# A change to a kernel

A Trainium2 kernel in raw Bass. Each change is traced through the code before it is run; then its result is given, and at the end why.

## The inputs

From the reference program:

~~~python
kernel_name = 'mk_flamingo_gated_d1_seqx_r4_fe80a8'
~~~

The reference program's inputs, by name, type and shape:

~~~text
x: float32 [32, 112, 256]
ctx_1024: float32 [32, 375, 256]
mask_BxS2_bk0: bool [32, 375]
g_xattn: float32 [1]
g_ffn: float32 [1]
L0_xattn_kv_gate: float32 []
L0_xattn_gamma_media: float32 [256]
L0_xattn_beta_media: float32 [256]
L0_xattn_gamma_lat: float32 [256]
L0_xattn_beta_lat: float32 [256]
L0_xattn_Wq: float32 [256, 512]
L0_xattn_Wk: float32 [256, 512]
L0_xattn_Wv: float32 [256, 512]
L0_xattn_Wout: float32 [512, 256]
L0_ffn_conf_w: float32 [8, 256]
L0_ffn_conf_b: float32 [8]
L0_ffn_gate_w: float32 [8, 1024, 256]
L0_ffn_up_w: float32 [8, 1024, 256]
L0_ffn_down_w: float32 [8, 256, 1024]
L0_ffn_wealth: float32 [8]
~~~

## The kernel

This version passes the check below. Parts that the changes do not touch are left out, as marked.

~~~python
from contextlib import ExitStack
import concourse.bass as bass
from concourse import mybir
F32 = mybir.dt.float32
F32R = mybir.dt.float32r
F16 = mybir.dt.float16
I32 = mybir.dt.int32
U8 = mybir.dt.uint8
ALU = mybir.AluOpType
ACT = mybir.ActivationFunctionType
AX = mybir.AxisListType
P = 128
B, S, D = 32, 112, 256
SC = 375
CJ, CP = 3, 125
KD = D // P
H, DH = 8, 64
INNER = H * DH
MB = INNER // P
NK = SC + S + 1
QC = NK
TC = NK + S
KC = 4
KR = NK // KC
E, I = 8, 1024
IB = I // P
SCALE = DH ** -0.5
EPS = 1e-5
NEG = -1e30
PQ, PZ, PK, PV_, NPIECE = 0, 2, 4, 4 + MB, 4 + MB + KC
PRO = 2 + NPIECE
QB = MB // 2
SLOT_PIECES = {0: [PQ, PQ + 1], 2: [PK, PK + 1], 3: [PK + 2], 4: [PK + 3, PV_], 5: [PV_ + 1], 6: [PV_ + 2], 7: [PV_ + 3]}
SLOTS = 3
LN_MAX = D ** 0.5
V_TOP = 2.0 ** 13
P_TOP = 2.0 ** 12
TOK = B * S
PAIRS = B // 2
CAP = TOK + P
NT = (2 * TOK + E * (P - 1)) // P
XROWS = E * CAP + P
XW = D + 2
WCOL = 3 * KD * I
WG, WU, WD = 0, KD * I, 2 * KD * I
WPB = B // E
WCH = WCOL // WPB
WLD = 6
RCHAIN = 26
CHOOSE_AT = {2: (2, 2, 1), 3: (2, 2, 1), 4: (2, 1, 1)}
def build(nc, x, ctxt, mask, scal, lnw, wqkv, wout, confw, confbw, wffn, out):
    xs = nc.dram_tensor("routed_rows", (XROWS, XW), F32).ap()
    wsp = nc.dram_tensor("split_experts", (E, P, 2, WCOL), F32).ap()
    ctx = ExitStack()
    with ctx:
        def sem(name):
            return ctx.enter_context(nc.semaphore(name))
        def sb(name, shape, dt, stack=ctx):
            return stack.enter_context(nc.sbuf_tensor(name, shape, dt))
        def psum(name, shape, stack):
            return stack.enter_context(nc.psum_tensor(name, shape, F32))
# ... lines 62 to 65 left out
        counts = sb("counts", [S, E], F32)
        turn = sb("turn", [1, 64], F32)
        before = sb("before", [1, E, E], F32)
        nt_i = sb("nt_i", [1, E], I32)
        nt_f = sb("nt_f", [1, E], F32)
        nt_cum = sb("nt_cum", [1, E, E], F32)
        tile_end = sb("tile_end", [1, E], F32)
        tile_end_i = sb("tile_end_i", [1, E], I32)
        pad_row_f = sb("pad_row_f", [1, E], F32)
        pad_row_i = sb("pad_row_i", [1, E], I32)
        past = sb("past", [1, 64, E], F32)
        jump = sb("jump", [1, E], F32)
        past_jump = sb("past_jump", [1, 64, E], F32)
        t_exp = sb("t_exp", [1, 64], F32)
        t_row = sb("t_row", [1, 64], F32)
        t_exp_i = sb("t_exp_i", [1, 64], I32)
        t_row_i = sb("t_row_i", [1, 64], I32)
        reg_off = sb("reg_off", [1, E], F32)
        padrows = sb("padrows", [P, XW], F32)
        pa = ExitStack()
        kT, v, qT = [None, None], [None, None], [None, None]
        kT[0] = sb("kT0", [P, 2, MB, NK], F32R, pa)
# ... lines 88 to 110 left out
        first_pref = sb("first_pref", [S, E], F32, pa)
# ... lines 112 to 169 left out
        W2 = sb("W2", [P, SLOTS, 2, WCOL], F32R, pb)
# ... lines 171 to 195 left out
        s_sim, s_max, s_exp, s_pt = sem("s_sim"), sem("s_max"), sem("s_exp"), sem("s_pt")
        s_pthi, s_ptlo, s_pv = sem("s_pthi"), sem("s_ptlo"), sem("s_pv")
        s_rinv, s_ao, s_aot, s_aohi, s_aolo, s_y, s_x1 = [sem(n) for n in (
            "s_rinv", "s_ao", "s_aot", "s_aohi", "s_aolo", "s_y", "s_x1")]
        s_bn1, s_mv1, s_rch1, s_rs1, s_z2, s_z2t, s_z2c, s_logit, s_lg = [sem(n) for n in (
            "s_bn1", "s_mv1", "s_rch1", "s_rs1", "s_z2", "s_z2t", "s_z2c", "s_logit", "s_lg")]
        s_rexp, s_route, s_oh, s_gexp, s_rank, s_slots, s_zcopy, s_scat = [sem(n) for n in (
            "s_rexp", "s_route", "s_oh", "s_gexp", "s_rank", "s_slots", "s_zcopy", "s_scat")]
        s_wst, s_whi, s_wlo, s_wput = sem("s_wst"), sem("s_whi"), sem("s_wlo"), sem("s_wput")
        s_padr, s_tab, s_tabch, s_padw, s_wld2 = [sem(n) for n in ("s_padr", "s_tab", "s_tabch", "s_padw", "s_wld2")]
        s_xt = [sem(f"s_xt{i}") for i in range(4)]
        s_xtp, s_xthi, s_xtlo, s_gu, s_silu, s_act = [sem(n) for n in (
            "s_xtp", "s_xthi", "s_xtlo", "s_gu", "s_silu", "s_act")]
        s_at, s_athi, s_atlo, s_down, s_yw, s_add = [sem(n) for n in (
            "s_at", "s_athi", "s_atlo", "s_down", "s_yw", "s_add")]
        def need(eng, semaphore, count):
            if not isinstance(count, int) or count > 0:
                eng.wait_ge(semaphore, count)
        def apart(eng):
            eng.sem_inc(s_carry, 1)
        def holds(b, lo, hi):
            return lo <= b <= hi if isinstance(b, int) else True
        def seq(b, n):
            if isinstance(b, int) and b > B - 3 and n >= PK:
                n -= KD
            return b * NPIECE + (PRO + n)
        def zseq(b, k):
            return k if isinstance(b, int) and b == 0 else seq(b - 2, PZ + k)
        def put_pads(eng, experts):
            for e in experts:
                r = eng.value_load(pad_row_i[0:1, e:e + 1], min_val=0, max_val=E * CAP - P)
                eng.dma_start(xs[bass.ds(r, P), :], padrows[:, :]).then_inc(s_padw, 16)
        block = ctx.enter_context(nc.Block())
        @block.sync
        def _(sp):
            def load_rows(b, p):
                need(sp, s_z, b - 1)
                apart(sp)
                bb = bass.ds(b, 1)
                sp.dma_start(xc[p][:, :, :], ctxt[bb, :, :].rearrange("a (p j) d -> (a p) j d", j=CJ)).then_inc(s_xc[p], 16)
                sp.dma_start(xl[p][:, :], x[bb, :, :].rearrange("a s d -> (a s) d")).then_inc(s_xc[p], 16)
            def load_mask(b, p):
                need(sp, s_madd, b - 1)
                apart(sp)
                sp.dma_start(mraw[p][:, :], mask[bass.ds(b, 1), :].to_broadcast([S, SC])).then_inc(s_mask[p], 16)
            def load_residual(b, p):
                need(sp, s_x1, b - 1)
                apart(sp)
                sp.dma_start(xres[p][:, :], x[bass.ds(b, 1), :, :].rearrange("a s d -> (a s) d")).then_inc(s_xres[p], 16)
            def store_x1(b, p):
                sp.wait_ge(s_x1, b + 1)
                apart(sp)
                sp.dma_start(out[bass.ds(b * S, S), :], x1[p][:, :]).then_inc(s_x1st[p], 16)
            def stage_weights(e, q):
                sp.wait_ge(s_wready, 1)
                need(sp, s_wlo, e * WPB + q)
                apart(sp)
                sp.dma_start(wstage, wffn[bass.ds(e, 1), :, q * WCH:(q + 1) * WCH].rearrange("a p c -> (a p) c")).then_inc(s_wst, 16)
            def put_weights(e, q):
                sp.wait_ge(s_wlo, e * WPB + q + 1)
                apart(sp)
                sp.dma_start(wsp[bass.ds(e, 1), :, :, q * WCH:(q + 1) * WCH].rearrange("a p h c -> (a p) h c"),
                             wparts[:, :, :].bitcast(F32)).then_inc(s_wput, 16)
            def turn_of(b, g, k):
                p = k % 2
                if holds(b, 0, B - 1):
                    load_rows(b, p)
                if holds(b, 1, B):
                    load_mask(b - 1, 1 - p)
                if holds(b, 4, B + 3):
                    load_residual(b - 4, p)
                if holds(b, 5, B + 4):
                    store_x1(b - 5, 1 - p)
                if holds(b, 4, B + 3):
                    put_weights(g - 1, k)
                if holds(b, 3, B + 2):
                    stage_weights(g if k == WPB - 1 else g - 1, (k + 1) % WPB)
            for b in range(2 * WPB):
                turn_of(b, b // WPB, b % WPB)
            with sp.Fori(2, E) as g:
                for k in range(WPB):
                    turn_of(g * WPB + k, g, k)
            for b in range(B, B + 4):
                turn_of(b, b // WPB, b % WPB)
            def load_expert(e):
                step_ = WCOL // WLD
                for c in range(WLD):
                    need(sp, s_wld2, 16 * (e * WLD + c))
                    sp.dma_start(W2[:, e % SLOTS, :, c * step_:(c + 1) * step_].bitcast(F32),
                                 wsp[e, :, :, c * step_:(c + 1) * step_]).then_inc(s_wld2, 16)
            sp.wait_ge(s_wput, 16 * B)
            sp.wait_ge(s_pv, H * (B - 1))
            sp.wait_ge(s_plo, seq(B - 2, NPIECE))
            load_expert(0)
            turn_of(B + 4, E + 1, 0)
            sp.wait_ge(s_padr, 1)
            put_pads(sp, range(0, E // 2))
            sp.wait_ge(s_pv, H * B)
            load_expert(1)
            sp.wait_ge(s_tab, 1)
            sp.wait_ge(s_scat, 64 * PAIRS)
            sp.wait_ge(s_x1st[0], 16 * PAIRS)
            sp.wait_ge(s_x1st[1], 16 * PAIRS)
            load_expert(2)
            for e in range(SLOTS, E):
                last = sp.value_load(tile_end_i[0:1, e - SLOTS:e - SLOTS + 1], min_val=0, max_val=NT)
                sp.wait_ge(s_down, last + 1)
                apart(sp)
                load_expert(e)
            sp.wait_ge(s_wld2, 16 * WLD * E)
        @block.gpsimd
        def _(pool):
            nc.gpsimd.memset(ident[:, :], 0.0).then_inc(s_ident, 1)
            nc.gpsimd.memset(ones[:, :], 1.0).then_inc(s_ident, 1)
            nc.gpsimd.memset(minus_half[:, :], -0.5)
            for i in range(2):
                nc.gpsimd.memset(pT[i][:, :, :, :].rearrange("p a k s -> p (a k s)").bitcast(F32), 0.0)
            nc.gpsimd.memset(mv[:, :, :], 1.0)
            nc.gpsimd.memset(zT[:, :, NK - 1:NK], 0.0)
# ... lines 315 to 327 left out
            pool.wait_ge(s_dconst, 1)
            pool.dma_start(xs[E * CAP:E * CAP + P, :], padrows[:, :]).then_inc(s_pad0, 16)
            pool.dma_start(out[TOK:TOK + P, :], padrows[:, 0:D]).then_inc(s_pad0, 16)
            def rstd(b):
                chain = [0]
                def link(ins):
                    chain[0] += 1
                    ins.then_inc(s_rch, 1)
                    pool.wait_ge(s_rch, b * 5 + chain[0])
                    apart(pool)
                pool.wait_ge(s_mv, b + 1)
                need(pool, s_z, b)
                apart(pool)
                link(nc.gpsimd.tensor_scalar(rs_t[:, :], mv[:, :, 1], EPS, None, ALU.add))
                link(nc.gpsimd.tensor_tensor(rs[:, :], rs_t[:, :], minus_half[:, :], ALU.pow))
                lat = rs[:, 3:4]
                link(nc.gpsimd.tensor_tensor(rs_t[:, 0:1], mv[:, 3, 1:2], lat, ALU.mult))
                link(nc.gpsimd.tensor_scalar(rs_t[:, 1:2], rs_t[:, 0:1], lat, EPS, ALU.mult, ALU.add))
                link(nc.gpsimd.tensor_tensor(rs_t[:, 2:3], rs_t[:, 1:2], minus_half[:, 0:1], ALU.pow))
                nc.gpsimd.tensor_tensor(lat, lat, rs_t[:, 2:3], ALU.mult).then_inc(s_rstd, 1)
            def rows_lo(b, p):
                pool.wait_ge(s_zhi, b + 1)
                apart(pool)
                nc.gpsimd.tensor_tensor(zTs[p][:, 1, :, :], zT[:, :, :], zTs[p][:, 0, :, :].bitcast(F32), ALU.subtract).then_inc(s_zsplit, 1)
            def mask_bias(b, p):
                pool.wait_ge(s_mask[p], load_count(b, p, 16))
                need(pool, s_max, H * (b - 1))
                apart(pool)
                nc.gpsimd.tensor_scalar(madd[p][:, 0:SC].rearrange("q (j r) -> q j r", j=CJ),
                                        mraw[p][:, :].rearrange("q (r j) -> q j r", j=CJ),
                                        NEG, None, ALU.mult).then_inc(s_madd, 1)
            def rstd1(b):
                pool.wait_ge(s_mv1, b + 1)
                apart(pool)
                nc.gpsimd.tensor_scalar(rs1[:, 0:1], mv1[:, 1:2], EPS, None, ALU.add).then_inc(s_rch1, 1)
                pool.wait_ge(s_rch1, b + 1)
                apart(pool)
                nc.gpsimd.tensor_tensor(rs1[:, 1:2], rs1[:, 0:1], minus_half[0:S, 0:1], ALU.pow).then_inc(s_rs1, 1)
            def split_weights(b):
                pool.wait_ge(s_wst, 16 * (b + 1) if isinstance(b, int) else b * 16 + 16)
                need(pool, s_wput, b * 16)
                apart(pool)
                nc.gpsimd.tensor_copy(wparts[:, 0, :], wstage).then_inc(s_whi, 1)
                pool.wait_ge(s_whi, b + 1)
                apart(pool)
                nc.gpsimd.tensor_tensor(wparts[:, 1, :], wstage, wparts[:, 0, :].bitcast(F32), ALU.subtract).then_inc(s_wlo, 1)
            def copy_rows(b, p, pair):
                pool.wait_ge(s_z2, b + 1)
                need(pool, s_scat, pair * 64)
                apart(pool)
                nc.gpsimd.tensor_copy(zrow[:, p, 0, 0:D], z2[p][:, :])
                nc.gpsimd.tensor_copy(zrow[:, p, 1, 0:D], z2[p][:, :]).then_inc(s_zcopy, 1)
            def scatter(pair):
                pool.wait_ge(s_slots, pair + 1)
                pool.wait_ge(s_zcopy, pair * 2 + 2)
                apart(pool)
                for p in range(2):
                    for c in range(2):
                        pool.indirect_dma_start(xs[:, :], bass.IndirectOffsetOnAxis(ap=slot_i[:, c, p:p + 1], axis=0),
                                                zrow[:, p, c, :], None).then_inc(s_scat, 16)
            def load_count(b, p, step):
                return (b // 2 + 1) * step if isinstance(b, int) else (b - p) * (step // 2) + step
            def body(b, p, j=None):
                tail_pair = (b - 1) // 2 if isinstance(b, int) else (j - 1 if p == 0 else j)
                if isinstance(b, int) and b == B - 1:
                    split_weights(b)
                if holds(b, 0, B - 2):
                    mask_bias(b + 1, 1 - p)
                if holds(b, 0, B - 3):
                    rows_lo(b + 2, p)
                if holds(b, 0, B - 4):
                    rstd(b + 3)
                if holds(b, 1, B):
                    rstd1(b - 1)
                if holds(b, 0, B - 2):
                    split_weights(b)
                if p == 1 and holds(b, 3, B + 1):
                    scatter((b - 3) // 2 if isinstance(b, int) else j - 1)
                if holds(b, 1, B):
                    copy_rows(b - 1, 1 - p, tail_pair)
            mask_bias(0, 0)
            rstd(0)
            rows_lo(0, 0)
            rstd(1)
            rows_lo(1, 1)
# ... lines 413 to 420 left out
            def load_tile(t, k):
                row = pool.value_load(t_row_i[0:1, t:t + 1] if isinstance(t, int) else t_row_i[0:1, bass.ds(t, 1)],
                                      min_val=0, max_val=E * CAP)
                pool.dma_start(xt[k][:, :], xs[bass.ds(row, P), :]).then_inc(s_xt[k], 16)
            def add_tile(t, k):
                pool.wait_ge(s_yw, t + 1)
                apart(pool)
                pool.indirect_dma_start(out[:, :], bass.IndirectOffsetOnAxis(ap=xt[k][:, D:D + 1].bitcast(I32), axis=0),
                                        ysb[k % 2][:, :], None, compute_op=ALU.add).then_inc(s_add, 16)
            def step(t, k):
                if holds(t, 2, NT):
                    pool.wait_ge(s_add, t * 16 - 16)
                    apart(pool)
                if holds(t, 0, NT - 3):
                    load_tile(t + 2, (k + 2) % 4)
                if holds(t, 1, NT):
                    add_tile(t - 1, (k - 1) % 4)
            pool.wait_ge(s_tab, 1)
            pool.wait_ge(s_scat, 64 * PAIRS)
            pool.wait_ge(s_padw, 16 * E)
            pool.wait_ge(s_pad0, 32)
            load_tile(0, 0)
            load_tile(1, 1)
            pool.wait_ge(s_x1st[0], 16 * PAIRS)
            pool.wait_ge(s_x1st[1], 16 * PAIRS)
            for t in range(3):
                step(t, t % 4)
# ... lines 448 to 450 left out
            for t in range(59, NT + 1):
                step(t, t % 4)
            pool.wait_ge(s_add, 16 * NT)
        @block.scalar
        def _(act):
            for i in range(3):
                act.dma_start(wr[:, i, :], wqkv[i, :, :]).then_inc(s_wld, 16)
            act.dma_start(wr[:, 3, :], wout[:, :]).then_inc(s_wld, 16)
            act.dma_start(scal_sb[:, :], scal[0:1, :].to_broadcast([P, 3])).then_inc(s_cld, 16)
            act.dma_start(lnv[:, :, :], lnw[:, :, :]).then_inc(s_cld, 16)
            act.dma_start(confT[:, :, :], confw[:, :, :]).then_inc(s_cld, 16)
            act.dma_start(confb[:, :, :].rearrange("p a e -> p (a e)"), confbw[0:1, :].to_broadcast([S, 2 * E])).then_inc(s_cld, 16)
            act.wait_ge(s_cld, 64)
            nc.scalar.activation(gates[:, :], scal_sb[:, 0:2], ACT.Tanh).then_inc(s_gate, 1)
# ... lines 465 to 469 left out
            def rows_out(b):
                need(act, s_zsplit, b)
                for k in range(KD):
                    act.wait_ge(s_piece, zseq(b, k) + 1)
                    nc.scalar.activation(zT[:, k, 0:SC], fP[k][:, 0:SC], ACT.Identity,
                                         bias=lnv[:, 1, k:k + 1], scale=lnv[:, 0, k:k + 1]).then_inc(s_phi, 1)
            def rows_hi(b, p):
                act.wait_ge(s_plo, zseq(b, KD - 1) + 1)
                nc.scalar.activation(zTs[p][:, 0, :, :], zT[:, :, :], ACT.Copy).then_inc(s_zhi, 1)
# ... lines 479 to 488 left out
            def exps(b, p, h):
                n = b * H + h
                act.wait_ge(s_max, n + 1)
                need(act, s_pt, n - 1)
                nc.scalar.activation(pr[h % 2][:, :], ms[h % 2][:, :], ACT.Exp, bias=nmax[p][:, h:h + 1], scale=-1.0,
                                     accum_out=rsum[p][:, h:h + 1]).then_inc(s_exp, 1)
            def probs_hi(b, h):
                n = b * H + h
                act.wait_ge(s_pt, n + 1)
                need(act, s_pv, n - 1)
                nc.scalar.activation(pT[h % 2][:, 0, :, 0:S], ptP[h % 2][0:KR, :, 0:S], ACT.Copy, scale=P_TOP).then_inc(s_pthi, 1)
            def heads_out_hi(b):
                act.wait_ge(s_aot, b + 1)
                nc.scalar.activation(aoT[:, 0, :, :], aoT_P, ACT.Copy).then_inc(s_aohi, 1)
            def norm2_out(b):
                act.wait_ge(s_z2t, b + 1)
                nc.scalar.activation(z2T[:, :, :], z2T_P, ACT.Copy).then_inc(s_z2c, 1)
            def route_exps(pair):
                act.wait_ge(s_lg, pair * 2 + 2)
                nc.scalar.activation(ex[:, :, :], lg[:, :, :], ACT.Exp, scale=-1.0).then_inc(s_rexp, 1)
            def route_gap(pair):
                act.wait_ge(s_oh, pair + 1)
                nc.scalar.activation(gexp[:, :], gap[:, :], ACT.Exp).then_inc(s_gexp, 1)
            def body(b, p, pair=None):
                for h in range(H):
                    if h == 4 and holds(b, 1, B):
                        heads_out_hi(b - 1)
                    if h == 7 and holds(b, 1, B):
                        norm2_out(b - 1)
                    if holds(b, 0, B - 3):
                        if h == 1:
                            rows_out(b + 2)
                        if h == 2:
                            rows_hi(b + 2, p)
                    if holds(b, 0, B - 2):
                        for n in SLOT_PIECES.get(h, []):
                            piece_hi(b + 1, 1 - p, n)
                    if h < 2 and holds(b, 1, B):
                        probs_hi(b - 1, H - 2 + h)
                    if h >= 2 and holds(b, 0, B - 1):
                        probs_hi(b, h - 2)
                    if holds(b, 0, B - 1):
                        exps(b, p, h)
                    if p == 1 and holds(b, 3, B + 1):
                        pair_ = (b - 3) // 2 if isinstance(b, int) else pair
                        if h == 1:
                            route_exps(pair_)
                        if h == 5:
                            route_gap(pair_)
# ... lines 538 to 552 left out
            def tile_hi(t, q):
                act.wait_ge(s_xtp, t + 1)
                nc.scalar.activation(xT[q][:, 0, :, :], xP[:, :, :], ACT.Copy).then_inc(s_xthi, 1)
            def silu(t, i):
                act.wait_ge(s_gu, t * 2 + (i + 1))
                need(act, s_act, (t - 1) * 2 + (i + 1))
                nc.scalar.activation(sg[i][:, :], gP[i][:, :], ACT.Silu).then_inc(s_silu, 1)
            def act_hi(t, q, i):
                act.wait_ge(s_at, t * 2 + (i + 1))
                need(act, s_down, t)
                nc.scalar.activation(aT[q][i][:, 0, :, :], aP[i][:, :, :], ACT.Copy).then_inc(s_athi, 1)
            def weigh(t, k):
                act.wait_ge(s_down, t + 2)
                need(act, s_add, (t - 1) * 16)
                nc.scalar.activation(ysb[k % 2][:, :], yP[:, :], ACT.Copy, scale=xt[k][:, D + 1:D + 2]).then_inc(s_yw, 1)
            def step(t, k):
                q = k % 2
                if holds(t, 0, NT - 1):
                    silu(t, 0)
                if holds(t, 1, NT):
                    act_hi(t - 1, 1 - q, 1)
                if holds(t, 0, NT - 2):
                    tile_hi(t + 1, 1 - q)
                if holds(t, 0, NT - 1):
                    silu(t, 1)
                if holds(t, 0, NT - 1):
                    act_hi(t, q, 0)
                if holds(t, 1, NT):
                    weigh(t - 1, (k - 1) % 4)
            act.wait_ge(s_padr, 1)
            put_pads(act, range(E // 2, E))
            act.wait_ge(s_tab, 1)
            act.wait_ge(s_scat, 64 * PAIRS)
            tile_hi(0, 0)
            for t in range(3):
# ... lines 588 to 594 left out
        def _(dve):
            dve.wait_ge(s_ident, 4)
            nc.vector.tensor_copy(turn[:, :], iot[0:1, :])
            nc.vector.tensor_tensor(before[:, :, :], iot2[:, 1, :, :], iot2[:, 0, :, :], ALU.is_le)
            nc.vector.tensor_scalar(reg_off[:, :], iot[0:1, 0:E], float(CAP), None, ALU.mult)
            nc.vector.tensor_copy(tok_id[:, 0:1], iot[0:S, 0:1])
            nc.vector.tensor_scalar(tok_id[:, 1:2], iot[0:S, 0:1], float(S), None, ALU.add)
            nc.vector.tensor_scalar(padrows[:, D:D + 1].bitcast(I32), iot[:, 0:1], float(TOK), None, ALU.add).then_inc(s_dconst, 1)
            for e in range(E):
                nc.vector.memset(regoff_b[:, e:e + 1], float(e * CAP))
                nc.vector.memset(first_pref[:, e:e + 1], float(E - e))
            dve.wait_ge(s_cld, 64)
            nc.vector.tensor_scalar(lnkv[:, :, :], lnv[:, 2:4, :], scal_sb[:, 2:3], None, ALU.mult).then_inc(s_reach, 1)
            dve.wait_ge(s_wld, 64)
            for i in (0, 1, 3):
                last = nc.vector.tensor_copy(ws[:, 0, i, :], wr[:, i, :])
            last.then_inc(s_wsplit, 1)
            dve.wait_ge(s_wsplit, 1)
            for i in (0, 1, 3):
                nc.vector.tensor_tensor(ws[:, 1, i, :], wr[:, i, :], ws[:, 0, i, :].bitcast(F32), ALU.subtract)
            dve.wait_ge(s_abs, 1)
            def vlink(n, ins):
                ins.then_inc(s_vch, 1)
                dve.wait_ge(s_vch, n)
# ... lines 619 to 642 left out
            def load_count(b, p, step):
                return (b // 2 + 1) * step if isinstance(b, int) else (b - p) * (step // 2) + step
# ... lines 645 to 655 left out
            def norm_rows(b, p):
                dve.wait_ge(s_rstd, b + 1)
                need(dve, s_piece, 0 if isinstance(b, int) and b == 0 else zseq(b - 1, KD - 1) + 1)
                for i in range(CJ):
                    nc.vector.tensor_scalar(z[0:CP, i, :], xc[p][:, i, :], mv[0:CP, i, 0:1], rs[0:CP, i:i + 1], ALU.subtract, ALU.mult)
                nc.vector.tensor_scalar(z[0:S, 3, :], xl[p][:, :], mv[0:S, 3, 0:1], rs[0:S, 3:4], ALU.subtract, ALU.mult).then_inc(s_z, 1)
            def latents_out(b):
                need(dve, s_zsplit, b)
                for k in range(KD):
                    dve.wait_ge(s_phi, zseq(b, k) + 1)
                    src = fP[k][:, SC:SC + S]
                    nc.vector.tensor_scalar(zT[:, k, SC:SC + S], src, lnkv[:, 0, k:k + 1], lnkv[:, 1, k:k + 1], ALU.mult, ALU.add)
                    nc.vector.tensor_scalar(zT[:, k, QC:QC + S], src, lnv[:, 2, k:k + 1], lnv[:, 3, k:k + 1], ALU.mult, ALU.add).then_inc(s_plo, 1)
            def piece_lo(b, p, n):
                dve.wait_ge(s_phi, seq(b - 1, n) + 1)
# ... lines 671 to 688 left out
            def probs_lo(b, h):
                n = b * H + h
                dve.wait_ge(s_pthi, n + 1)
                nc.vector.scalar_tensor_tensor(out=pT[h % 2][:, 1, :, 0:S], in0=ptP[h % 2][0:KR, :, 0:S], scalar=P_TOP,
                                               in1=pT[h % 2][:, 0, :, 0:S], op0=ALU.mult, op1=ALU.subtract).then_inc(s_ptlo, 1)
            def heads_out(b, p):
                dve.wait_ge(s_pv, b * H + H)
                nc.vector.reciprocal(rinv[:, :], rsum[p][:, :]).then_inc(s_rinv, 1)
                dve.wait_ge(s_rinv, b + 1)
                need(dve, s_aot, b)
                nc.vector.tensor_tensor(ao[:, :].rearrange("p (h d) -> p h d", h=H), oP[0:S, :].rearrange("p (h d) -> p h d", h=H),
                                        rinv[:, :].unsqueeze(2).to_broadcast([S, H, DH]), ALU.mult).then_inc(s_ao, 1)
            def heads_out_lo(b):
                dve.wait_ge(s_aohi, b + 1)
                nc.vector.tensor_tensor(aoT[:, 1, :, :], aoT_P, aoT[:, 0, :, :].bitcast(F32), ALU.subtract).then_inc(s_aolo, 1)
# ... lines 704 to 715 left out
            def norm2(b, p):
                dve.wait_ge(s_rs1, b + 1)
                need(dve, s_zcopy, b - 1)
                nc.vector.tensor_scalar(z2[p][:, :], x1[p][:, :], mv1[:, 0:1], rs1[:, 1:2], ALU.subtract, ALU.mult).then_inc(s_z2, 1)
            def per_expert(ap):
                return ap.unsqueeze(1).to_broadcast([S, 2, E])
            def per_batch(ap):
                return ap.unsqueeze(2).to_broadcast([S, 2, E])
            chain = [0]
            def after_last(pair):
                need(dve, s_route, pair * RCHAIN + chain[0])
            def link(ins):
                chain[0] += 1
                ins.then_inc(s_route, 1)
            def choose(pair, n):
# ... lines 731 to 754 left out
                if n == 13:
                    after_last(pair)
                    nc.vector.tensor_tensor(gap[:, :], top[:, 1, :], top[:, 0, :], ALU.subtract)
                    nc.vector.tensor_tensor(both[:, :, :], oh[:, 0, :, :], oh[:, 1, :, :], ALU.add).then_inc(s_oh, 1)
            def route_rank(pair):
                dve.wait_ge(s_rank, pair + 1)
                link(nc.vector.tensor_tensor(tmp[:, :, :], rank_P.rearrange("p (a e) -> p a e", a=2), per_expert(counts[:, :]), ALU.add))
                after_last(pair)
                link(nc.vector.tensor_tensor(counts[:, :], counts[:, :], tot_P, ALU.add))
# ... lines 764 to 778 left out
                    nc.vector.tensor_copy(zrow[:, :, c, D:D + 1].bitcast(I32), tok_id[:, :].unsqueeze(2))
                    nc.vector.tensor_copy(zrow[:, :, c, D + 1:D + 2], wt[:, c, :].unsqueeze(2))
                after_last(pair)
                for c, chosen in ((0, tmp), (1, bids)):
                    link(nc.vector.tensor_reduce(slot_c[:, c, :], chosen[:, :, :], AX.X, ALU.add))
                after_last(pair)
                nc.vector.tensor_copy(slot_i[:, :, :], slot_c[:, :, :]).then_inc(s_slots, 1)
                link(nc.vector.tensor_scalar(tok_id[:, :], tok_id[:, :], float(2 * S), None, ALU.add))
                assert chain[0] == RCHAIN, chain[0]
            def pad_rows():
                after_last(PAIRS - 1)
                tlink(nc.vector.tensor_tensor(pad_row_f[:, :], counts[0:1, :], reg_off[:, :], ALU.add))
                nc.vector.tensor_copy(pad_row_i[:, :], pad_row_f[:, :]).then_inc(s_padr, 1)
            tchain = [0]
            def tlink(ins):
                tchain[0] += 1
                ins.then_inc(s_tabch, 1)
                dve.wait_ge(s_tabch, tchain[0])
            def body(b, p, j=None):
                for h in range(H):
                    routing = p == 1 and holds(b, 3, B + 1)
                    if routing:
                        pair_ = (b - 3) // 2 if isinstance(b, int) else j - 1
                    def choose_some(point):
                        if routing and h in CHOOSE_AT:
                            done = sum(sum(CHOOSE_AT[i]) for i in CHOOSE_AT if i < h) + sum(CHOOSE_AT[h][:point])
                            for n in range(done, done + CHOOSE_AT[h][point]):
                                choose(pair_, n)
                    if holds(b, 0, B - 1):
                        masked_max(b, p, h)
                    if h == 3 and holds(b, 1, B):
                        heads_out(b - 1, 1 - p)
                    choose_some(0)
                    if h == 0 and holds(b, 2, B + 1):
                        logits(b - 2, p, (b - 2) // 2 if isinstance(b, int) else j - 1)
                    if h == 1 and holds(b, 0, B - 3):
                        latents_out(b + 2)
                    if holds(b, 0, B - 2):
                        for n in SLOT_PIECES.get(h, []):
                            piece_lo(b + 1, 1 - p, n)
                    if h == 4 and holds(b, 1, B):
                        heads_out_lo(b - 1)
                    if h == 6 and holds(b, 1, B):
                        norm2(b - 1, 1 - p)
                    choose_some(1)
                    if h == 5 and routing:
                        if holds(b, 0, B - 1):
                            dve.wait_ge(s_pthi, b * H + (h - 1))
                        route_rank(pair_)
                    if h < 2 and holds(b, 1, B):
                        probs_lo(b - 1, H - 2 + h)
                    if h >= 2 and holds(b, 0, B - 1):
                        probs_lo(b, h - 2)
                    choose_some(2)
                    if h == 5 and isinstance(b, int) and b == B + 1:
                        pad_rows()
                    if h == 5 and holds(b, 1, B):
                        residual(b - 1, 1 - p)
                    if holds(b, 0, B - 4):
                        if h == 3:
                            norm_stats(b + 3, 1 - p)
                        if h == 7:
                            norm_rows(b + 3, 1 - p)
                    if routing:
                        if h == 6:
                            route_weights(pair_)
                        if h == 7:
                            route_place(pair_)
            def logits(b, p, pair):
                dve.wait_ge(s_logit, b + 1)
                need(dve, s_rexp, pair)
                nc.vector.tensor_tensor(lg[:, p, :], lg_P, confb[:, 0, :], ALU.add).then_inc(s_lg, 1)
            norm_stats(0, 0)
            norm_rows(0, 0)
# ... lines 853 to 860 left out
            norm_stats(2, 0)
            norm_rows(2, 0)
            body(0, 0)
            body(1, 1)
            with dve.Fori(1, PAIRS - 2) as j:
                body(j * 2, 0, j)
                body(j * 2 + 1, 1, j)
            for b in range(B - 4, B + 2):
                body(b, b % 2)
            cnt = counts[0:1, :]
            tlink(nc.vector.tensor_scalar(nt_i[:, :], cnt, float(P - 1), None, ALU.add))
            tlink(nc.vector.tensor_scalar(nt_i[:, :], nt_i[:, :], P.bit_length() - 1, None, ALU.arith_shift_right))
            tlink(nc.vector.tensor_copy(nt_f[:, :], nt_i[:, :]))
            tlink(nc.vector.tensor_tensor(nt_cum[:, :, :], before[:, :, :], nt_f[:, :].unsqueeze(1).to_broadcast([1, E, E]), ALU.mult))
            tlink(nc.vector.tensor_reduce(tile_end[:, :], nt_cum[:, :, :], AX.X, ALU.add))
            tlink(nc.vector.tensor_copy(tile_end_i[:, :], tile_end[:, :]))
            tlink(nc.vector.tensor_tensor(past[:, :, :], turn[:, :].unsqueeze(2).to_broadcast([1, 64, E]),
                                          tile_end[:, :].unsqueeze(1).to_broadcast([1, 64, E]), ALU.is_ge))
            tlink(nc.vector.tensor_reduce(t_exp[:, :], past[:, :, :], AX.X, ALU.add))
            tlink(nc.vector.tensor_scalar(t_exp_i[:, :], t_exp[:, :], float(E - 1), None, ALU.min))
            tlink(nc.vector.tensor_scalar(jump[:, :], nt_f[:, :], -float(P), float(CAP), ALU.mult, ALU.add))
            tlink(nc.vector.tensor_tensor(past_jump[:, :, :], past[:, :, :], jump[:, :].unsqueeze(1).to_broadcast([1, 64, E]), ALU.mult))
            tlink(nc.vector.tensor_reduce(t_row[:, :], past_jump[:, :, :], AX.X, ALU.add))
            tlink(nc.vector.scalar_tensor_tensor(out=t_row[:, :], in0=turn[:, :], scalar=float(P), in1=t_row[:, :], op0=ALU.mult, op1=ALU.add))
            nc.vector.tensor_scalar(t_row_i[:, :], t_row[:, :], float(E * CAP), None, ALU.min).then_inc(s_tab, 1)
            def tile_lo(t, q):
                dve.wait_ge(s_xthi, t + 1)
                nc.vector.tensor_tensor(xT[q][:, 1, :, :], xP[:, :, :], xT[q][:, 0, :, :].bitcast(F32), ALU.subtract).then_inc(s_xtlo, 1)
            def gated(t, i):
                dve.wait_ge(s_silu, t * 2 + (i + 1))
                need(dve, s_at, (t - 1) * 2 + (i + 1))
                nc.vector.tensor_tensor(act_h[i][:, :], uP[i][:, :], sg[i][:, :], ALU.mult).then_inc(s_act, 1)
            def act_lo(t, q, i):
                dve.wait_ge(s_athi, t * 2 + (i + 1))
                nc.vector.tensor_tensor(aT[q][i][:, 1, :, :], aP[i][:, :, :], aT[q][i][:, 0, :, :].bitcast(F32), ALU.subtract).then_inc(s_atlo, 1)
            def step(t, k):
                q = k % 2
                if holds(t, 0, NT - 1):
                    gated(t, 0)
                if holds(t, 1, NT):
                    act_lo(t - 1, 1 - q, 1)
                if holds(t, 0, NT - 2):
                    tile_lo(t + 1, 1 - q)
                if holds(t, 0, NT - 1):
                    gated(t, 1)
                if holds(t, 0, NT - 1):
                    act_lo(t, q, 0)
            dve.wait_ge(s_scat, 64 * PAIRS)
            tile_lo(0, 0)
            for t in range(3):
# ... lines 911 to 917 left out
        def _(pe):
            PARTS = [(0, 0), (0, 1), (1, 0)]
            def product(o, lhs, rhs, blocks):
                todo = [(k, a, c) for k in range(blocks) for a, c in PARTS]
                for n, (k, a, c) in enumerate(todo):
                    last = nc.tensor.matmul(o, lhs(k, a), rhs(k, c), start=n == 0, stop=n == len(todo) - 1)
                return last
            def weight(i):
                return ws[:, :, i, :].rearrange("p h (k c) -> p h k c", k=KD)
            def bank_free(number):
                need(pe, s_phi, number - 1)
                need(pe, s_plo, number - 1)
            def rows_T(b):
                pe.wait_ge(s_z, b + 1)
                for k in range(KD):
                    bank_free(zseq(b, k))
                    for i in range(CJ):
                        nc.tensor.transpose(fP[k][:, i * CP:(i + 1) * CP], z[0:CP, i, k * P:(k + 1) * P], ident[0:CP, 0:CP])
                    nc.tensor.transpose(fP[k][:, SC:SC + S], z[0:S, 3, k * P:(k + 1) * P], ident[0:S, 0:S]).then_inc(s_piece, 1)
# ... lines 937 to 955 left out
            def sims(b, p, h):
                n = b * H + h
                if h % 2 == 0:
                    pe.wait_ge(s_plo, seq(b - 1, PK + h // 2) + 1)
                need(pe, s_max, n - 1)
                r = slice((h % 2) * DH, (h % 2) * DH + DH)
                product(simP[h % 2][0:S, 0:NK], lambda k, a: qT[p][r, a, h // 2, :], lambda k, a: kT[p][r, a, h // 2, :], 1).then_inc(s_sim, 1)
# ... lines 963 to 977 left out
            def heads_T(b):
                pe.wait_ge(s_ao, b + 1)
                need(pe, s_z2c, b)
                for m in range(MB):
                    last = nc.tensor.transpose(aoT_P[:, m, :], ao[:, m * P:(m + 1) * P], ident[0:S, 0:S])
                last.then_inc(s_aot, 1)
            def out_proj(b):
                pe.wait_ge(s_aolo, b + 1)
                wo = ws[:, :, 3, :].rearrange("p h (m d) -> p h m d", m=MB)
                product(y_P, lambda k, a: aoT[:, a, k, :], lambda k, a: wo[:, a, k, :], MB).then_inc(s_y, 1)
            def norm2_T(b, p):
                pe.wait_ge(s_z2, b + 1)
                for k in range(KD):
                    last = nc.tensor.transpose(z2T_P[:, k, :], z2[p][:, k * P:(k + 1) * P], ident[0:S, 0:S])
                last.then_inc(s_z2t, 1)
            def confidences(b):
                pe.wait_ge(s_z2c, b + 1)
                need(pe, s_lg, b)
                for k in range(KD):
                    last = nc.tensor.matmul(lg_P, z2T[:, k, :], confT[:, k, :], start=k == 0, stop=k == KD - 1)
                last.then_inc(s_logit, 1)
# ... lines 999 to 1006 left out
            def body(b, p, pair=None):
                for h in range(H):
                    if holds(b, 0, B - 1):
                        sims(b, p, h)
                    if holds(b, 1, B):
                        if h == 4:
                            heads_T(b - 1)
                        if h == 5:
                            out_proj(b - 1)
                    if h == 1 and holds(b, 0, B - 3):
                        rows_T(b + 2)
                    if holds(b, 0, B - 2):
                        for n in SLOT_PIECES.get(h, []):
                            piece(b + 1, 1 - p, n)
                    if h < 2 and holds(b, 1, B):
                        probs_T(b - 1, H - 2 + h)
                    if h == 5 and p == 1 and holds(b, 3, B + 1):
                        ranks(b, (b - 3) // 2 if isinstance(b, int) else pair)
                    if h >= 2 and holds(b, 0, B - 1):
                        probs_T(b, h - 2)
                    if h < 3 and holds(b, 1, B):
                        values(b - 1, 1 - p, H - 3 + h)
                    if h >= 3 and holds(b, 0, B - 1):
                        values(b, p, h - 3)
                    if holds(b, 1, B):
                        if h == 6:
                            norm2_T(b - 1, 1 - p)
                        if h == 7:
                            confidences(b - 1)
            pe.wait_ge(s_const, 1)
            pe.wait_ge(s_vch, 5)
            for k in range(KD):
                last = nc.tensor.matmul(fP[0][:, 0:INNER], ones[:, :], absw[:, k * INNER:(k + 1) * INNER], start=k == 0, stop=k == KD - 1)
            last.then_inc(s_vsum, 1)
            pe.wait_ge(s_wready, 1)
            rows_T(0)
# ... lines 1043 to 1054 left out
            def tile_T(t, k):
                pe.wait_ge(s_xt[k], t // 4 * 16 + 16 if isinstance(t, int) else (t - k) * 4 + 16)
                need(pe, s_xtlo, t)
                for i in range(KD):
                    last = nc.tensor.transpose(xP[:, i, :], xt[k][:, i * P:(i + 1) * P], ident[:, :])
                last.then_inc(s_xtp, 1)
            def weights_of(slot_, a, off, n):
                return W2[:, bass.ds(slot_, 1), a, off:off + n].rearrange("p s c -> p (s c)")
            def gate_up(t, q, i, slot_):
                if i == 0:
                    pe.wait_ge(s_xtlo, t + 1)
                need(pe, s_act, (t - 1) * 2 + (i + 1))
                for o, w in ((gP[i], WG), (uP[i], WU)):
                    last = product(o[:, :], lambda k, a: xT[q][:, a, k, :],
                                   lambda k, a: weights_of(slot_, a, w + k * I + i * 512, 512), KD)
                last.then_inc(s_gu, 1)
            def act_T(t, i):
                pe.wait_ge(s_act, t * 2 + (i + 1))
                need(pe, s_atlo, (t - 1) * 2 + (i + 1))
                for m in range(IB // 2):
                    last = nc.tensor.transpose(aP[i][:, m, :], act_h[i][:, m * P:(m + 1) * P], ident[:, :])
                last.then_inc(s_at, 1)
            def down(t, q, slot_):
                pe.wait_ge(s_atlo, t * 2 + 2)
                need(pe, s_yw, t)
                product(yP[:, :], lambda k, a: aT[q][k // 4][:, a, k % 4, :],
                        lambda k, a: weights_of(slot_, a, WD + k * D, D), IB).then_inc(s_down, 1)
            def expert_of(t):
                ap = t_exp_i[0:1, t:t + 1] if isinstance(t, int) else t_exp_i[0:1, bass.ds(t, 1)]
                return pe.value_load(ap, min_val=0, max_val=E - 1)
            def step(t, k, e, slot_, last_slot):
                q = k % 2
                if holds(t, 0, NT - 1):
                    pe.wait_ge(s_wld2, e * (16 * WLD) + 16 * WLD)
                    gate_up(t, q, 0, slot_)
                if holds(t, 1, NT):
                    act_T(t - 1, 1)
                if holds(t, 0, NT - 2):
                    tile_T(t + 1, (k + 1) % 4)
                if holds(t, 0, NT - 1):
                    gate_up(t, q, 1, slot_)
                if holds(t, 1, NT):
                    down(t - 1, 1 - q, last_slot)
                if holds(t, 0, NT - 1):
                    act_T(t, 0)
            def steps(last_slot, turns):
                for t, k in turns:
# ... lines 1102 to 1106 left out
                    last_slot = slot_
            pe.wait_ge(s_tab, 1)
            tile_T(0, 0)
            pe.sem_inc(s_down, 1)
# ... lines 1111 to 1114 left out
def kernel(**inputs):
# ... lines 1116 to 1120 left out
    def blocks(w):
        r, c = w.shape[-2:]
        w = w.reshape(w.shape[:-2] + (r // P, P, c))
        return np.moveaxis(w, -3, -2).reshape(w.shape[:-3] + (P, r // P * c))
# ... lines 1125 to 1138 left out
    aps = {k: nc.dram_tensor(k, w.shape, mybir.dt.from_np(w.dtype), kind="ExternalInput").ap() for k, w in data.items()}
    out = nc.dram_tensor("out", (TOK + P, D), F32, kind="ExternalOutput").ap()
# ... lines 1141 to 1144 left out
~~~

## The check

Each version is built for the chip and then run in the instruction-level simulator with its race detector on. The run must end, and the outputs must be finite and agree with the reference within bounds. A version can fail by a data race, a semaphore race, a deadlock, NaN or inf, wrong values, a read of memory that it has not written, or a refusal by the build. The simulator fills memory that was never written with NaN and refuses most reads of bytes that still belong to an earlier tile.

## Change 1, to the kernel above

~~~diff
--- before.py
+++ after.py
@@ -45,7 +45,8 @@
 WG, WU, WD = 0, KD * I, 2 * KD * I
 WPB = B // E
 WCH = WCOL // WPB
-WLD = 6
+WLD, WAHEAD = 12, 3
+ORDER = (0, 2, 3, 1, 4, 5, 6, 7)
 RCHAIN = 26
 CHOOSE_AT = {2: (2, 2, 1), 3: (2, 2, 1), 4: (2, 1, 1)}
 def build(nc, x, ctxt, mask, scal, lnw, wqkv, wout, confw, confbw, wffn, out):
@@ -75,6 +76,16 @@
         pad_row_i = sb("pad_row_i", [1, E], I32)
         past = sb("past", [1, 64, E], F32)
         jump = sb("jump", [1, E], F32)
+        want = sb("want", [1, E], F32)
+        key = sb("key", [1, E], F32)
+        ahead = sb("ahead", [1, E, E], F32)
+        rank = sb("rank", [1, E], F32)
+        at_place = sb("at_place", [1, E, E], F32)
+        placed = sb("placed", [1, E, E], F32)
+        order_f = sb("order_f", [1, E], F32)
+        order_i = sb("order_i", [1, E], I32)
+        region = sb("region", [1, E + 1], F32)
+        cnt_p = sb("cnt_p", [1, E], F32)
         past_jump = sb("past_jump", [1, 64, E], F32)
         t_exp = sb("t_exp", [1, 64], F32)
         t_row = sb("t_row", [1, 64], F32)
@@ -202,7 +213,7 @@
         s_rexp, s_route, s_oh, s_gexp, s_rank, s_slots, s_zcopy, s_scat = [sem(n) for n in (
             "s_rexp", "s_route", "s_oh", "s_gexp", "s_rank", "s_slots", "s_zcopy", "s_scat")]
         s_wst, s_whi, s_wlo, s_wput = sem("s_wst"), sem("s_whi"), sem("s_wlo"), sem("s_wput")
-        s_padr, s_tab, s_tabch, s_padw, s_wld2 = [sem(n) for n in ("s_padr", "s_tab", "s_tabch", "s_padw", "s_wld2")]
+        s_order, s_padr, s_tab, s_tabch, s_padw, s_wld2 = [sem(n) for n in ("s_order", "s_padr", "s_tab", "s_tabch", "s_padw", "s_wld2")]
         s_xt = [sem(f"s_xt{i}") for i in range(4)]
         s_xtp, s_xthi, s_xtlo, s_gu, s_silu, s_act = [sem(n) for n in (
             "s_xtp", "s_xthi", "s_xtlo", "s_gu", "s_silu", "s_act")]
@@ -277,31 +288,33 @@
                     turn_of(g * WPB + k, g, k)
             for b in range(B, B + 4):
                 turn_of(b, b // WPB, b % WPB)
-            def load_expert(e):
+            def load_expert(n):
+                e = sp.value_load(order_i[0:1, n:n + 1], min_val=0, max_val=E - 1)
                 step_ = WCOL // WLD
                 for c in range(WLD):
-                    need(sp, s_wld2, 16 * (e * WLD + c))
-                    sp.dma_start(W2[:, e % SLOTS, :, c * step_:(c + 1) * step_].bitcast(F32),
-                                 wsp[e, :, :, c * step_:(c + 1) * step_]).then_inc(s_wld2, 16)
+                    need(sp, s_wld2, 16 * (n * WLD + max(0, c - WAHEAD + 1)))
+                    sp.dma_start(W2[:, n % SLOTS, :, c * step_:(c + 1) * step_].bitcast(F32),
+                                 wsp[bass.ds(e, 1), :, :, c * step_:(c + 1) * step_].rearrange("a p h c -> (a p) h c")).then_inc(s_wld2, 16)
+            sp.wait_ge(s_order, 1)
             sp.wait_ge(s_wput, 16 * B)
             sp.wait_ge(s_pv, H * (B - 1))
             sp.wait_ge(s_plo, seq(B - 2, NPIECE))
             load_expert(0)
+            sp.wait_ge(s_pv, H * B)
+            load_expert(1)
             turn_of(B + 4, E + 1, 0)
             sp.wait_ge(s_padr, 1)
             put_pads(sp, range(0, E // 2))
-            sp.wait_ge(s_pv, H * B)
-            load_expert(1)
             sp.wait_ge(s_tab, 1)
             sp.wait_ge(s_scat, 64 * PAIRS)
             sp.wait_ge(s_x1st[0], 16 * PAIRS)
             sp.wait_ge(s_x1st[1], 16 * PAIRS)
             load_expert(2)
-            for e in range(SLOTS, E):
-                last = sp.value_load(tile_end_i[0:1, e - SLOTS:e - SLOTS + 1], min_val=0, max_val=NT)
+            for n in range(SLOTS, E):
+                last = sp.value_load(tile_end_i[0:1, n - SLOTS:n - SLOTS + 1], min_val=0, max_val=NT)
                 sp.wait_ge(s_down, last + 1)
                 apart(sp)
-                load_expert(e)
+                load_expert(n)
             sp.wait_ge(s_wld2, 16 * WLD * E)
         @block.gpsimd
         def _(pool):
@@ -389,7 +402,7 @@
                 return (b // 2 + 1) * step if isinstance(b, int) else (b - p) * (step // 2) + step
             def body(b, p, j=None):
                 tail_pair = (b - 1) // 2 if isinstance(b, int) else (j - 1 if p == 0 else j)
-                if isinstance(b, int) and b == B - 1:
+                if holds(b, 0, B - 1):
                     split_weights(b)
                 if holds(b, 0, B - 2):
                     mask_bias(b + 1, 1 - p)
@@ -399,8 +412,6 @@
                     rstd(b + 3)
                 if holds(b, 1, B):
                     rstd1(b - 1)
-                if holds(b, 0, B - 2):
-                    split_weights(b)
                 if p == 1 and holds(b, 3, B + 1):
                     scatter((b - 3) // 2 if isinstance(b, int) else j - 1)
                 if holds(b, 1, B):
@@ -603,6 +614,8 @@
             for e in range(E):
                 nc.vector.memset(regoff_b[:, e:e + 1], float(e * CAP))
                 nc.vector.memset(first_pref[:, e:e + 1], float(E - e))
+                nc.vector.memset(want[:, e:e + 1], float(ORDER[e] + 1))
+            nc.vector.memset(region[:, E:E + 1], float(E * CAP))
             dve.wait_ge(s_cld, 64)
             nc.vector.tensor_scalar(lnkv[:, :, :], lnv[:, 2:4, :], scal_sb[:, 2:3], None, ALU.mult).then_inc(s_reach, 1)
             dve.wait_ge(s_wld, 64)
@@ -785,6 +798,20 @@
                 nc.vector.tensor_copy(slot_i[:, :, :], slot_c[:, :, :]).then_inc(s_slots, 1)
                 link(nc.vector.tensor_scalar(tok_id[:, :], tok_id[:, :], float(2 * S), None, ALU.add))
                 assert chain[0] == RCHAIN, chain[0]
+            def over(ap):
+                return ap.unsqueeze(1).to_broadcast([1, E, E])
+            def order_experts():
+                after_last(PAIRS - 2)
+                tlink(nc.vector.scalar_tensor_tensor(out=key[:, :], in0=counts[0:1, :], scalar=float(E), in1=first_pref[0:1, :],
+                                                     op0=ALU.mult, op1=ALU.add))
+                tlink(nc.vector.tensor_tensor(ahead[:, :, :], over(key[:, :]), key[:, :].unsqueeze(2).to_broadcast([1, E, E]), ALU.is_ge))
+                tlink(nc.vector.tensor_reduce(rank[:, :], ahead[:, :, :], AX.X, ALU.add))
+                tlink(nc.vector.tensor_tensor(at_place[:, :, :], over(rank[:, :]), want[:, :].unsqueeze(2).to_broadcast([1, E, E]), ALU.is_equal))
+                tlink(nc.vector.tensor_tensor(placed[:, :, :], at_place[:, :, :], over(turn[:, 0:E]), ALU.mult))
+                tlink(nc.vector.tensor_reduce(order_f[:, :], placed[:, :, :], AX.X, ALU.add))
+                nc.vector.tensor_copy(order_i[:, :], order_f[:, :]).then_inc(s_order, 1)
+                tlink(nc.vector.tensor_tensor(placed[:, :, :], at_place[:, :, :], over(reg_off[:, :]), ALU.mult))
+                tlink(nc.vector.tensor_reduce(region[:, 0:E], placed[:, :, :], AX.X, ALU.add))
             def pad_rows():
                 after_last(PAIRS - 1)
                 tlink(nc.vector.tensor_tensor(pad_row_f[:, :], counts[0:1, :], reg_off[:, :], ALU.add))
@@ -830,6 +857,8 @@
                     if h >= 2 and holds(b, 0, B - 1):
                         probs_lo(b, h - 2)
                     choose_some(2)
+                    if h == 5 and isinstance(b, int) and b == B - 1:
+                        order_experts()
                     if h == 5 and isinstance(b, int) and b == B + 1:
                         pad_rows()
                     if h == 5 and holds(b, 1, B):
@@ -867,21 +896,24 @@
                 body(j * 2 + 1, 1, j)
             for b in range(B - 4, B + 2):
                 body(b, b % 2)
-            cnt = counts[0:1, :]
-            tlink(nc.vector.tensor_scalar(nt_i[:, :], cnt, float(P - 1), None, ALU.add))
+            tlink(nc.vector.tensor_tensor(placed[:, :, :], at_place[:, :, :], over(counts[0:1, :]), ALU.mult))
+            tlink(nc.vector.tensor_reduce(cnt_p[:, :], placed[:, :, :], AX.X, ALU.add))
+            tlink(nc.vector.tensor_scalar(nt_i[:, :], cnt_p[:, :], float(P - 1), None, ALU.add))
             tlink(nc.vector.tensor_scalar(nt_i[:, :], nt_i[:, :], P.bit_length() - 1, None, ALU.arith_shift_right))
             tlink(nc.vector.tensor_copy(nt_f[:, :], nt_i[:, :]))
-            tlink(nc.vector.tensor_tensor(nt_cum[:, :, :], before[:, :, :], nt_f[:, :].unsqueeze(1).to_broadcast([1, E, E]), ALU.mult))
+            tlink(nc.vector.tensor_tensor(nt_cum[:, :, :], before[:, :, :], over(nt_f[:, :]), ALU.mult))
             tlink(nc.vector.tensor_reduce(tile_end[:, :], nt_cum[:, :, :], AX.X, ALU.add))
             tlink(nc.vector.tensor_copy(tile_end_i[:, :], tile_end[:, :]))
             tlink(nc.vector.tensor_tensor(past[:, :, :], turn[:, :].unsqueeze(2).to_broadcast([1, 64, E]),
                                           tile_end[:, :].unsqueeze(1).to_broadcast([1, 64, E]), ALU.is_ge))
             tlink(nc.vector.tensor_reduce(t_exp[:, :], past[:, :, :], AX.X, ALU.add))
             tlink(nc.vector.tensor_scalar(t_exp_i[:, :], t_exp[:, :], float(E - 1), None, ALU.min))
-            tlink(nc.vector.tensor_scalar(jump[:, :], nt_f[:, :], -float(P), float(CAP), ALU.mult, ALU.add))
+            tlink(nc.vector.tensor_tensor(jump[:, :], region[:, 1:E + 1], region[:, 0:E], ALU.subtract))
+            tlink(nc.vector.scalar_tensor_tensor(out=jump[:, :], in0=nt_f[:, :], scalar=-float(P), in1=jump[:, :], op0=ALU.mult, op1=ALU.add))
             tlink(nc.vector.tensor_tensor(past_jump[:, :, :], past[:, :, :], jump[:, :].unsqueeze(1).to_broadcast([1, 64, E]), ALU.mult))
             tlink(nc.vector.tensor_reduce(t_row[:, :], past_jump[:, :, :], AX.X, ALU.add))
             tlink(nc.vector.scalar_tensor_tensor(out=t_row[:, :], in0=turn[:, :], scalar=float(P), in1=t_row[:, :], op0=ALU.mult, op1=ALU.add))
+            tlink(nc.vector.tensor_scalar(t_row[:, :], t_row[:, :], region[:, 0:1], None, ALU.add))
             nc.vector.tensor_scalar(t_row_i[:, :], t_row[:, :], float(E * CAP), None, ALU.min).then_inc(s_tab, 1)
             def tile_lo(t, q):
                 dve.wait_ge(s_xthi, t + 1)
~~~

### Trace

1. Hunks in order.
- Constants: `WLD` 6→12, `WAHEAD` 3, `ORDER` added.
- SBUF: ten small partition-0 tensors, among them `want`, `key`, `rank`, `order_i`, `region`, `cnt_p`.
- Semaphore `s_order` added.
- sync: `load_expert(n)` reads expert `e` from `order_i`, loads 12 chunks and has a new throttle on `s_wld2`. Load 1 moves ahead of `turn_of(B + 4, ...)` and of the `s_padr` wait.
- gpsimd: `split_weights(b)` moves to the top of `body`.
- vector: memsets of `want` and `region[E]`; `order_experts` at b=31, h=5; the tile table is rebuilt in place order.

2. Shapes of the loads. `WCOL` = 3·2·1024 = 6144, so `step_` = 512. The destination `W2[:, n % SLOTS, :, 512c:512c+512]` is [128, 2, 512]. The source `wsp[bass.ds(e, 1), ...]` with "a p h c -> (a p) h c" is [128, 2, 512] too. Twelve chunks cover 6144. PE waits for `e * (16 * WLD) + 16 * WLD`: 192 for place 0, 1536 for place 7, equal to the final sum 16·12·8.

3. Does the ordering arithmetic give a permutation? `key` = 8·count + (8−e). The second term runs over 1..8, once each, so no two keys agree. `ahead[i,j]` = key[j] ≥ key[i], so `rank` runs 1..8 with 1 the largest. `want` is (1,3,4,2,5,6,7,8), and each row of `at_place` has a single one. `order_f[i]` sums j over that one, using `turn` = 0..7. All values are small integers, exact in fp32.

4. Is `counts` settled when `order_experts` reads it? At b=31 the routed pair is (31−3)//2 = 14 = `PAIRS - 2`. `route_rank` runs earlier in h=5, and `after_last(PAIRS - 2)` waits for its last link. Each later step but the copy to `order_i` goes through `tlink`, which increments and waits. The next update of `counts`, for pair 15, follows the linked `key` on the same engine. `order_i` is copied after the linked reduction, and sync takes `s_order` ≥ 1 before the `value_load`. Its writer and first reader are therefore ordered.

5. Tile table. For place n, t_row = 128t + region[0] + Σ(region[i+1] − region[i] − 128·nt[i]) over i<n, which is region[n] + 128·(t − tile_end[n−1]). Past the last place the sum is at least `E * CAP`, because `region[E]` was memset to that, and `ALU.min` clamps it. `t_exp` is now a place; the W2 slot `n % SLOTS` and `tile_end_i[n - SLOTS]` use places as well. The selection of `slot_` sits in `steps`, partly left out. The refill at n=3 waits for `s_down` ≥ tile_end[0]+1, and PE's initial `sem_inc(s_down, 1)` accounts for the one.

6. Can the moved `split_weights(b)` close a cycle? It waits for stage b, issued in sync turn b+3. That turn needs `s_z` ≥ b+2 (z of batch b+1), `s_madd` ≥ b+1, `s_x1` ≥ b−1 and `s_wlo` ≥ b.
- b=0: `s_z` ≥ 2 and `s_madd` ≥ 1 come from the prologue's `rstd(1)` and `mask_bias(0, 0)`.
- b=16: `s_z` ≥ 18 needs `rstd(17)` from pool body 14; `s_madd` ≥ 17 is `mask_bias(16)` from body 15; `s_x1` ≥ 15 needs residual(14) in vector body 15, where the latents wait for `rows_lo(16)` from pool body 14.
- b=31: `load_rows` no longer applies; `s_wlo` ≥ 31 comes from body 30.

None needs the part of pool body b that now follows the split. Every b in 0..31 is still split once: the old pair of conditions covered 0..30 and 31. No cycle shows in printed code.

7. Load 1 has moved. Before, it followed both `s_padr` and `s_pv` ≥ H·B; now only the latter and load 0. W2 is in stack `pb`, and may reuse `pa`. Slot 1 covers 49152 B, from 49152 to 98304 within W2. `kT`, `v`, `qT` of parity 1 are finished at `s_pv` = 256. `first_pref` is also in `pa`, and `choose` may read it until b=33. Whether it lies under slot 1 depends on allocations left out. This stays a risk without a finding. For `order_experts` itself, the read of `first_pref` precedes `s_order`, hence all loads.

8. Now the throttle: `need(sp, s_wld2, 16 * (n * WLD + max(0, c - WAHEAD + 1)))`. Before, `need(sp, s_wld2, 16 * (e * WLD + c))` waited for every issued load, so one DMA at most was outstanding on the semaphore. The new trips for n=0:
- c=0, 1, 2: no wait; loads 0, 1, 2 are issued.
- c=3: waits for 16 while three loads, each adding 16, are in flight.
- c=4: waits for 32, with four issued.
- c=11: waits for 144, with eleven issued (176 possible).

For n=1, c=0 waits for 192, exact again; c=3 waits for 208 with 240 possible. The pattern repeats for n=7: 1344 at c=0, 1360 at c=3.

9. Does queue order settle which load meets the wait for 16? The Trainium skill's DMA page says completion is not FIFO per issuing engine, that each SDMA engine contributes its part on its own, and that two in-flight DMAs sharing a semaphore can fill each other's count; it asks for one semaphore per in-flight slot. So 16 can come from load 0, 1 or 2, or from a mixture. Issue from one sync queue does not close the question.

10. Does the ambiguity damage data? Chunks write disjoint columns, c=0 of the next expert waits for the full total, and PE waits for full totals. The early waits only limit depth. No stale read or wrong value follows. Yet the check separately counts a wait that different increments can meet, and c=3 is such a wait, whatever the data. Elsewhere `s_xt` has four semaphores, `s_xc` and `s_x1st` two, and gpsimd's `s_add` wait of 16t−16 covers every add issued so far.

11. Remaining places. `region[:, 0:1]` is a one-partition pointer scalar matching `t_row`. New two-input vector instructions all start at partition 0. The semaphore `s_padw` is waited for only at its total of 128, so moving the pads leaves that count unambiguous. SBUF growth is about 1 KiB.

12. Weighing. The arithmetic, handoffs and pool order close. The `pa` overlap under slot 1 is possible but cannot be established. The `s_wld2` waits from n=0, c=3 onward are ambiguous on every schedule by construction, and are met before any expert tile is computed. The forecast is a semaphore race on `s_wld2`; the doubt is whether the detector accepts throttle waits on one issuing queue.

Verdict before the run: it fails with a semaphore race (chance of passing: 32 in 100).

### Result

The version failed with a semaphore race.

~~~text
SemaphoreRace: SP (I-10681) waits for semaphore $173 s_wld2 >= 16, which can be met by SP (I-450) (incremented it to 16) and also by SP (I-460) (incremented it to 48): on hardware the wait may pass after either.
~~~

## Trying a fix

Steps 8 and 9 found it: at n=0, c=3 the `s_wld2` wait for 16 meets the first load's increment (I-450, to 16) or the third's (I-460, to 48). The repair tried here uses one semaphore per in-flight load, followed by PE's wait and SP's final wait.

~~~diff
--- before.py
+++ after.py
@@ -214,5 +214,6 @@
             "s_rexp", "s_route", "s_oh", "s_gexp", "s_rank", "s_slots", "s_zcopy", "s_scat")]
         s_wst, s_whi, s_wlo, s_wput = sem("s_wst"), sem("s_whi"), sem("s_wlo"), sem("s_wput")
-        s_order, s_padr, s_tab, s_tabch, s_padw, s_wld2 = [sem(n) for n in ("s_order", "s_padr", "s_tab", "s_tabch", "s_padw", "s_wld2")]
+        s_order, s_padr, s_tab, s_tabch, s_padw = [sem(n) for n in ("s_order", "s_padr", "s_tab", "s_tabch", "s_padw")]
+        s_wld2 = [sem(f"s_wld2_{i}") for i in range(WAHEAD)]
         s_xt = [sem(f"s_xt{i}") for i in range(4)]
         s_xtp, s_xthi, s_xtlo, s_gu, s_silu, s_act = [sem(n) for n in (
@@ -293,7 +294,7 @@
                 step_ = WCOL // WLD
                 for c in range(WLD):
-                    need(sp, s_wld2, 16 * (n * WLD + max(0, c - WAHEAD + 1)))
+                    need(sp, s_wld2[c % WAHEAD], 16 * ((n * WLD + c) // WAHEAD))
                     sp.dma_start(W2[:, n % SLOTS, :, c * step_:(c + 1) * step_].bitcast(F32),
-                                 wsp[bass.ds(e, 1), :, :, c * step_:(c + 1) * step_].rearrange("a p h c -> (a p) h c")).then_inc(s_wld2, 16)
+                                 wsp[bass.ds(e, 1), :, :, c * step_:(c + 1) * step_].rearrange("a p h c -> (a p) h c")).then_inc(s_wld2[c % WAHEAD], 16)
             sp.wait_ge(s_order, 1)
             sp.wait_ge(s_wput, 16 * B)
@@ -316,5 +317,6 @@
                 apart(sp)
                 load_expert(n)
-            sp.wait_ge(s_wld2, 16 * WLD * E)
+            for i in range(WAHEAD):
+                sp.wait_ge(s_wld2[i], 16 * (WLD // WAHEAD) * E)
         @block.gpsimd
         def _(pool):
@@ -1118,5 +1120,6 @@
                 q = k % 2
                 if holds(t, 0, NT - 1):
-                    pe.wait_ge(s_wld2, e * (16 * WLD) + 16 * WLD)
+                    for i in range(WAHEAD):
+                        pe.wait_ge(s_wld2[i], e * (16 * (WLD // WAHEAD)) + 16 * (WLD // WAHEAD))
                     gate_up(t, q, 0, slot_)
                 if holds(t, 1, NT):
~~~

Each semaphore has at most one load outstanding, because its next load waits for all its earlier ones. An expert adds 64 to each of three, so PE waits for 64e + 64 and SP ends at 512. Two more semaphores are needed, 12 loads split evenly by three, and any left-out use of `s_wld2` would break. The larger doubt is the earlier load 1: slot 1 may cover `first_pref` or another tensor of `pa` still read in the tail. Chance of passing: 73 in 100.

The patched version passed the check.

The run confirms that the report is gone and that no later fault shows in the simulator; the patched version was not run on a chip. The patch cures the fault: each of SP's waits on the three semaphores counts all loads issued on its semaphore before, and a load that one of PE's waits leaves uncounted was issued only after the counted ones had ended. One semaphore per load in flight serves here only to keep loads in flight: by the same rule, waiting before each load for every issued load on a single semaphore would be unambiguous too, but would take the look-ahead back. The limit of three in flight is kept, and the full stop between experts goes: place 1 may start while chunks 10 and 11 of place 0 are in flight. No other printed place needs mending.

## Why change 1 failed

The rule is that of the message, backed by the Trainium skill's DMA page: completion is not FIFO per issuing engine, so a count below the total already issued names no particular load while the loads in flight are unordered. An uncounted increment is safe when it is ordered after the wait or after the increments that the wait counted. Here it was neither. Before the change, `16 * (e * WLD + c)` waited for every load issued before.

On a chip the code shows no data harm from this wait (not run): chunks write disjoint columns, while PE and the next expert's c=0 wait for full totals. Only the depth limit becomes loose.

The trace in hindsight. The forecast was right, and by the real cause. Step 8 decided it with its count and step 9 with the ordering rule; the counts in step 8 hold when recounted. The result settles step 12's doubt: the detector does object to a throttle wait on one issuing queue. Step 12 says too much of the waits "from n=0, c=3 onward": those at c=0, 1 and 2 of each later place are not ambiguous, since every load they count had ended before the uncounted ones were issued, and the waits of places 3 to 7 come after SP's wait on `s_down`, not before any expert tile is computed. Step 7's doubt about `first_pref` under slot 1 rested on left-out allocations. The patched version keeps that load order and passes, which settles it for the simulator only. Step 5 left the `slot_` choice in `steps` open, and step 6 relied on a prologue partly left out; the pass shows no fault in either.

To carry over. When a change lets several DMAs run ahead on one semaphore, compare each wait's count with the total already issued on it. If the total is larger, look at the uncounted increments: each is safe when it is ordered after the wait or after the increments that the wait counts. If one is ordered after neither, the wait does not say which DMA met it; either wait for the whole total, or, to keep the DMAs in flight, give each in-flight slot its own semaphore.
